# A change to a kernel

A Trainium2 kernel in raw Bass. Each change is traced through the code before it is run; then its result is given, and at the end why.

## The inputs

The reference program's inputs, by name, type and shape:

~~~text
L0_attn_a_x: float32 [16, 256, 128]
L0_attn_a_Wq: float32 [128, 128]
L0_attn_a_bq: float32 [128]
L0_attn_a_Wk: float32 [128, 128]
L0_attn_a_bk: float32 [128]
L0_attn_a_Wv: float32 [128, 128]
L0_attn_a_bv: float32 [128]
L0_attn_a_Wp: float32 [128, 128]
L0_attn_a_bp: float32 [128]
L0_attn_b_Wq: float32 [128, 128]
L0_attn_b_bq: float32 [128]
L0_attn_b_Wk: float32 [128, 128]
L0_attn_b_bk: float32 [128]
L0_attn_b_Wv: float32 [128, 128]
L0_attn_b_bv: float32 [128]
L0_attn_b_Wo: float32 [128, 128]
L0_attn_b_bo: float32 [128]
L0_attn_b_rel_emb: float32 [257, 8]
L0_ffn_gate_weight: float32 [8, 128]
L0_ffn_w1: float32 [8, 512, 128]
L0_ffn_b1: float32 [8, 512]
L0_ffn_w2: float32 [8, 128, 512]
L0_ffn_b2: float32 [8, 128]
~~~

## The kernel

This version passes the check below. Parts that the changes do not touch are left out, as marked.

~~~python
from contextlib import ExitStack
import concourse.bass as bass
from concourse import mybir
F32 = mybir.dt.float32
F16 = mybir.dt.float16
I32 = mybir.dt.int32
ALU = mybir.AluOpType
ACT = mybir.ActivationFunctionType
AX = mybir.AxisListType
P = 128
B, T, D = 16, 256, 128
NT = B * T
TILES = NT // P
HEADS, DH = 16, 8
G = 4
SLOTS = HEADS // G
KH = T // P
NB = 2
PAIRS = B // NB
GT = NB * T
QH = T // 2
QCOLS = NB * HEADS * QH
EXPERTS, HID = 8, 512
HC = HID // P
BLOCKS = NT // 512
GATED = 4 * 128 * 6
EPS = 1e-5
REL = 2 * T - 1
REL_MAX = 128
MROW = 24
MSCALE = 256.0
SCALE = float(DH) ** -0.5
ONE = 2
BLK = 10
class Setup:
    def __init__(self, sem):
        self.x = sem("x")
        self.consts = sem("consts")
        self.weights = sem("weights")
        self.alpha = sem("alpha")
        self.sign = sem("sign")
        self.binar = sem("binar")
        self.tr = sem("tr")
        self.evac = sem("evac")
        self.split = sem("split")
        self.ready = sem("ready")
        self.ones = sem("ones")
# ... lines 48 to 57 left out
        self.high = sem("high")
        self.low = sem("low")
        self.logit = sem("logit")
        self.logit_out = sem("logit_out")
class Attention:
    def __init__(self, sem):
        self.bias = sem("bias")
        self.proj = sem("proj")
        self.evac = sem("evac")
        self.t16 = sem("t16")
        self.split = sem("split")
        self.qm = sem("qm")
        self.v = sem("v")
        self.v_out = sem("v_out")
        self.e = sem("e")
        self.e_high = sem("e_high")
        self.e_low = sem("e_low")
        self.s1 = sem("s1")
        self.s1_used = sem("s1_used")
# ... lines 77 to 93 left out
    def __init__(self, sem):
        self.cnt = sem("cnt")
        self.tot = sem("tot")
        self.step = sem("step")
        self.gate = sem("gate")
# ... lines 99 to 103 left out
        self.gst = sem("gst")
# ... lines 105 to 110 left out
        self.gated = sem("gated")
# ... lines 112 to 115 left out
def network(nc, x, wa, wb, bias_a, bias_b, bv_a, bv_b, bp_a, bp_b, rel, masks, ident, gate, w1, b1, w2, b2, out):
    with ExitStack() as ctx:
        def sb(name, shape, dt):
            return ctx.enter_context(nc.sbuf_tensor(name, shape, dt))
# ... lines 120 to 127 left out
        mask = sb("mask", [P, 2], F32)
# ... lines 129 to 131 left out
        qkb = [sb(f"qkb{n}", [P, 2 * SLOTS], F32) for n in "ab"]
# ... lines 133 to 140 left out
        gt32 = sb("gt32", [P, EXPERTS], F32)
        b1s = sb("b1s", [P, EXPERTS * HC], F32)
        b2s = sb("b2s", [EXPERTS, D], F32)
        share = sb("share", [P, 16384], F16)
        w1h, w1l, w2h, w2l = (share[:, 4096 * n:4096 * n + 4096] for n in range(4))
        qm = [share[:, 8192 * n:8192 * n + 8192] for n in range(2)]
        ks = [sb(f"ks{n}", [P, SLOTS * GT], F16) for n in range(2)]
        qs = sb("qs", [P, SLOTS * GT], F16)
        x32 = sb("x32", [P, 4, 512], F32)
        t16 = sb("t16", [P, 2, 512], F16)
        vp = [sb(f"vp{n}", [P, NB * KH * HEADS * 32], F32) for n in range(2)]
        pt = sb("pt", [P, 4, KH * G * QH], F32)
        rmax = sb("rmax", [P, KH, P], F32)
        r2 = sb("r2", [P, P], F32)
        m3 = sb("m3", [P, 32], F32)
        m3h = sb("m3h", [P, 32], F16)
        osb = sb("osb", [P, SLOTS * QH], F32)
        rden = sb("rden", [P, HEADS], F32)
        asb = sb("asb", [P, P], F32)
        ats = sb("ats", [P, P], F32)
        lg = sb("lg", [P, TILES * EXPERTS], F32)
        cnt = sb("cnt", [P, 3], F16)
        tv = sb("tv", [P, 8], F32)
        ti = sb("ti", [P, 11], I32)
        flags = sb("flags", [P, 3], F32)
        big = sb("big", [P, 32768], F16)
# ... lines 167 to 180 left out
        gst = big[:, 20480:20544].bitcast(F32)
        gtt = big[0:EXPERTS, 20544:21568].bitcast(F32)
        xn = big[:, 28672:30720].bitcast(F32).rearrange("p (a b) -> p a b", a=2)
        zt = big[:, 31232:31744].bitcast(F32)
        junk = [big[:, 31744 + 256 * n:32000 + 256 * n] for n in range(3)]
        ps = ctx.enter_context(nc.psum_tensor("ps", [P, 8, 512], F32))
        def region(u):
            return ps[:, 2 + u % 3, :]
        def sem(phase):
            return lambda name: ctx.enter_context(nc.semaphore(f"{phase}_{name}"))
        su = Setup(sem("setup"))
        LN = [LayerNorm(sem(f"ln{n}")) for n in range(4)]
        AT = [Attention(sem(f"attn{n}")) for n in "ab"]
        TH = [Threshold(sem(f"thr{n}")) for n in range(2)]
        FF = [Experts(sem(f"ffn{n}")) for n in range(2)]
        out_done = ctx.enter_context(nc.semaphore("out_done"))
        block = ctx.enter_context(nc.Block())
        def heads(cols, b, slot):
            return cols.rearrange("p (g b s q) -> p g b s q", g=G, b=NB, s=SLOTS)[:, :, b, slot, :]
        def since(eng, sem, n):
            if not isinstance(n, int) or n > 0:
                eng.wait_ge(sem, n)
        @block.sync
        def _(sp):
# ... lines 205 to 214 left out
            for a in range(2):
# ... lines 216 to 227 left out
                if a == 1:
                    sp.wait_ge(s.s2, 32 * PAIRS)
                    for dst, src in ((raw1, w1), (raw2, w2)):
                        sp.dma_start(dst, src).then_inc(FF[1].raw, 16)
            sp.wait_ge(FF[1].gated, ONE + BLOCKS * EXPERTS)
            for n in range(4):
                sp.dma_start(out[:, 1024 * n:1024 * n + 1024], xs[:, 1024 * n:1024 * n + 1024]).then_inc(out_done, 16)
            sp.wait_ge(out_done, 64)
        QUERIES = range(4)
        KEYS_VALUES = range(4, 10)
        def beside(p, qh, projections, rel_on):
            t, pn = 2 * p + qh + 1, p + 1 + qh
            return [("relative", k, t) for k in range(16)] * rel_on + [("first", k, t) for k in range(16)] \
                + [("maxima", 0, t)] + [("project", k, pn) for k in projections]
        def before(rel_on):
            return [("project", k, 0) for k in range(10)] + [("project", k, 1) for k in QUERIES] \
                + beside(0, -1, [], rel_on)
        def portion(v, part, items, projections):
            n = len(items) - len(projections) - 1
            if v < 6:
                c = 2 * v + part
                return range(n * c // 12, n * (c + 1) // 12 + (c == 11))
            return range(n + 1 + len(projections) * (v - 6) // 2, n + 1 + len(projections) * (v - 5) // 2) if part else []
        def bank(n):
            return ps[:, (0, 1, 5)[n % 3], :]
        def pe_setup(pe):
            pe.wait_ge(su.consts, 176)
            pe.wait_ge(su.weights, 48)
            for k in range(2 * BLK):
                raw = rawa if k < BLK else rawb
                if k == 0:
                    pe.wait_ge(su.binar, 1)
                if k >= 2:
                    pe.wait_ge(su.evac, k - 1)
                kk = k % BLK
                nc.tensor.transpose(ps[:, k % 2, 0:P], raw[:, kk * P:kk * P + P], ident32[:]).then_inc(su.tr, 1)
        def groups(first, rest):
            return [(first, 0), (first, 1)], [(rest, 0), (first, 2), (rest, 1), (first, 3)], [(rest, 6), (rest, 7)]
        def pe_ln(pe, s, logits):
            def transposes(n, j):
                pe.wait_ge(s.normed, n + 1)
                pe.wait_ge(s.normed2, n + 1)
                since(pe, s.low, n - 1)
                for t in range(4):
                    m = nc.tensor.transpose(ps[:, j, t * P:t * P + P], xn[:, j, t * P:t * P + P], ident32[:])
                m.then_inc(s.tr, 1)
            def scores(n, j):
                if not logits:
                    return
                pe.wait_ge(s.low, n + 1)
                for t in range(4):
                    c = (n * 4 + t) * P
                    o = ps[:, 2, bass.ds((n * 4 + t) * EXPERTS, EXPERTS)]
                    nc.tensor.matmul(o, xh[:, bass.ds(c, P)], gth[:], start=True, stop=False)
                    nc.tensor.matmul(o, xh[:, bass.ds(c, P)], gtl[:], start=False, stop=False)
                    m = nc.tensor.matmul(o, xl[:, bass.ds(c, P)], gth[:], start=False, stop=True)
                m.then_inc(s.logit, 1)
# ... lines 285 to 292 left out
        def pe_attn(pe, a):
            s = AT[a]
            rel_on = a == 1
            def left(kind, k, x):
                if kind == "relative":
                    pe.wait_ge(s.e_low, 16 * x + k + 1)
                elif kind == "first":
                    pe.wait_ge(s.s1_used, 16 * x + k + 1)
                elif kind == "maxima":
                    pe.wait_ge(s.m3, x + 1)
                elif k < 8:
                    pe.wait_ge(s.evac, 8 * x + k + 1)
                else:
                    pe.wait_ge(s.v_out, 4 * x + 2 * (k - 7))
# ... lines 307 to 322 left out
            def relative(o, u, p, par, qh):
                kh, qc = u // 8, u % 8
                if u == 0:
                    pe.wait_ge(s.qm, 8 * p + 4 * qh + 4)
                cols = qm[par][:, qh * QCOLS:(qh + 1) * QCOLS]
                for j in range(16):
                    q = qc * 16 + j
                    w0 = T - 1 - (qh * QH + q) + kh * P
                    m = nc.tensor.matmul(o[:, j * 32:j * 32 + 32], relh[:, w0:w0 + P],
                                         cols[:, q:q + (NB * HEADS - 1) * QH + 1:QH], start=True, stop=True)
                m.then_inc(s.e, 1)
            def scores(o, b, slot, kh, par, qh, low):
                o = o.rearrange("p (g q) -> p g q", g=G)
                kcol = slot * GT + b * T + kh * P
                m = nc.tensor.matmul(o, ks[par][:, kcol:kcol + P],
                                     heads(qm[par][:, qh * QCOLS:(qh + 1) * QCOLS], b, slot), start=True, stop=not rel_on)
                if rel_on:
                    e = slice(kh * QCOLS, (kh + 1) * QCOLS)
                    m = nc.tensor.matmul(o, ident16[:], heads(eh[qh][:, e], b, slot), start=False, stop=not low)
                    if low:
                        m = nc.tensor.matmul(o, ident16[:], heads(el[qh][:, e], b, slot), start=False, stop=True)
                return m
            def first_pass(o, w, p, par, qh):
                b, slot, kh = w // 8, w // 2 % 4, w % 2
                if w == 0:
                    pe.wait_ge(s.split, 8 * (p + 1))
                    pe.wait_ge(s.qm, 8 * p + 4 * qh + 4)
                    if rel_on:
                        pe.wait_ge(s.e_high, 16 * (2 * p + qh + 1))
                scores(o, b, slot, kh, par, qh, False).then_inc(s.s1, 1)
            def max_transpose(o, t):
                pe.wait_ge(s.r2, t + 1)
                nc.tensor.transpose(o[:, 0:P], r2[:], ident32[:]).then_inc(s.rt, 1)
            def work(items, n, p, par, qh):
                if n >= 3:
                    left(*items[n - 3])
                kind, k, x = items[n]
                if kind == "project":
                    prep(bank(n), k, x)
                elif kind == "relative":
                    relative(bank(n), k, p, par, qh)
                elif kind == "first":
                    first_pass(bank(n), k, p, par, qh)
                else:
                    max_transpose(bank(n), x)
# ... lines 368 to 393 left out
            def out_transpose(n):
                pe.wait_ge(s.o_copy, n + 1)
                since(pe, s.x_new, n)
                for slot in range(SLOTS):
                    m = nc.tensor.transpose(ps[:, 7, slot * QH:slot * QH + QH], osb[:, slot * QH:slot * QH + QH],
                                            ident32[:])
                m.then_inc(s.ot, 1)
            def back_transpose(n):
                pe.wait_ge(s.a, n + 1)
                nc.tensor.transpose(ps[:, 7, 0:P], asb[:], ident32[:]).then_inc(s.at, 1)
            def project(n):
                pe.wait_ge(s.at_copy, n + 1)
                nc.tensor.matmul(ps[:, 7, 0:P], ats[:], wpt[a][:], start=True, stop=True).then_inc(s.pp, 1)
            def step(p, par, qh, projections, first=False, ahead=True):
                t = 2 * p + qh
                pn, parn, qn = (p, par, 1) if qh == 0 else (p + 1, 1 - par, 0)
                items = beside(p, qh, projections, rel_on)
                for v in range(8):
                    second_pass(v, t, par, qh)
                    if v == 0 and ahead:
                        if qh == 0:
                            pe.wait_ge(s.evac, 8 * PAIRS if isinstance(p, int) and p == PAIRS - 1 else 8 * p + 12)
                        else:
                            pe.wait_ge(s.v_out, 4 * (p + 2))
                    for part in range(2):
                        if part == 0 and not first:
                            if v == 0:
                                pv(7, t - 1, p if qh else p - 1, par if qh else 1 - par)
                            if v == 1:
                                out_transpose(2 * t - 1)
                            if v == 2:
                                back_transpose(2 * t - 1)
                            if v == 3:
                                project(2 * t - 1)
                        if part == 0 and v == 5:
                            out_transpose(2 * t)
                        if part == 1 and v:
                            pv(v - 1, t, p, par)
                        if part == 1 and v == 6:
                            back_transpose(2 * t)
                        if part == 1 and v == 7:
                            project(2 * t)
                        for n in portion(v, part, items, projections) if ahead else []:
                            work(items, n, pn, parn, qn)
            pe.wait_ge(LN[2 * a].low, 8)
            items = before(rel_on)
            for n in range(len(items)):
# ... lines 441 to 455 left out
        def pe_threshold(pe, s):
            pe.wait_ge(s.cnt, 1)
            nc.tensor.matmul(ps[:, 6, 0:1], ones16[:], cnt[:, 0:1], start=True, stop=True).then_inc(s.tot, 1)
            with pe.Fori(0, 15) as i:
                pe.wait_ge(s.cnt, 3 * i + 4)
                nc.tensor.matmul(ps[:, 6, 0:3], ones16[:], cnt[:], start=True, stop=True).then_inc(s.tot, 1)
            pe.wait_ge(s.cnt, 47)
            nc.tensor.matmul(ps[:, 6, 0:1], ones16[:], cnt[:, 0:1], start=True, stop=True).then_inc(s.tot, 1)
        def pe_ffn(pe, s, ln):
            def up(i, e):
                for c in range(HC):
                    n = HC * (EXPERTS * i + e) + c
                    since(pe, s.gelu, ONE + n - HC + 1)
                    w = slice(e * HID + c * P, e * HID + c * P + P)
                    tok = bass.ds(i * 512, 512)
                    nc.tensor.matmul(ps[:, c, :], w1h[:, w], xh[:, tok], start=True, stop=False)
                    nc.tensor.matmul(ps[:, c, :], w1h[:, w], xl[:, tok], start=False, stop=False)
                    nc.tensor.matmul(ps[:, c, :], w1l[:, w], xh[:, tok], start=False, stop=True).then_inc(s.mm1, 1)
            def down(i, e):
                n = EXPERTS * i + e
                hi, lo = ((hh, hl), (hh2, hl2))[e % 2]
                pe.wait_ge(s.low, ONE + HC * (n + 1))
                pe.wait_ge(s.high, HC * (n + 1))
                pe.wait_ge(s.gated, ONE + n - 1)
                for t in range(4):
                    for c in range(HC):
                        h = slice(c * 512 + t * P, c * 512 + t * P + P)
                        w = slice((e * HC + c) * P, (e * HC + c + 1) * P)
                        o = ps[:, 4 + e % 2, t * P:t * P + P]
                        nc.tensor.matmul(o, hi[:, h], w2h[:, w], start=c == 0, stop=False)
                        nc.tensor.matmul(o, hi[:, h], w2l[:, w], start=False, stop=False)
                        m = nc.tensor.matmul(o, lo[:, h], w2h[:, w], start=False, stop=c == HC - 1)
                m.then_inc(s.mm2, 1)
            def tokens(i, last):
                for e in range(1, EXPERTS + 1 - last):
                    up(i + e // EXPERTS, e % EXPERTS)
                    if e == 1:
                        pe.wait_ge(s.gst, i + 1)
                        pe.wait_ge(s.b2_used, ONE + i)
                        for t in range(4):
                            m = nc.tensor.transpose(ps[0:EXPERTS, 6, t * P:t * P + P],
                                                    gst[:, t * EXPERTS:(t + 1) * EXPERTS], ident32[:])
                        m.then_inc(s.gT, 1)
                    if e == 2:
                        pe.wait_ge(s.gTs, i + 1)
                        for t in range(4):
                            m = nc.tensor.matmul(ps[:, 7, t * P:t * P + P], gtt[:, t * P:t * P + P], b2s[:],
                                                 start=True, stop=True)
                        m.then_inc(s.b2, 1)
                    down(i, e - 1)
            pe.wait_ge(ln.low, 8)
            pe.wait_ge(ln.logit_out, 1)
            pe.wait_ge(s.w_high, 2)
# ... lines 509 to 515 left out
        def _(pe):
# ... lines 517 to 528 left out
            pe_ffn(pe, FF[1], LN[3])
        def act_ln(act, s):
            def normalise(n, j):
                since(act, s.tr, n - 1)
                for t in range(2, 4):
                    k = n * 4 + t
                    m = nc.scalar.activation(xn[:, j, t * P:t * P + P], xs[:, bass.ds(k * P, P)], ACT.Identity,
                                             bias=lnv[:, 3, bass.ds(k, 1)], scale=lnv[:, 7, bass.ds(k, 1)])
                m.then_inc(s.normed2, 1)
            def high(n, j):
                act.wait_ge(s.tr, n + 1)
                nc.scalar.activation(xh[:, bass.ds(n * 512, 512)], ps[:, j, :], ACT.Copy).then_inc(s.high, 1)
            act.wait_ge(s.col, 1)
            nc.scalar.activation(lnv[:, 3, :], lnv[:, 2, :], ACT.Sqrt).then_inc(s.sqrt, 1)
            act.wait_ge(s.cols, 1)
            begin, loop, end = groups(normalise, high)
            for stage, n in begin:
                stage(n, n % 2)
            with act.Fori(0, 3) as i:
                for stage, n in loop:
                    stage(2 * i + n, n % 2)
            for stage, n in end:
                stage(n, n % 2)
        def act_attn(act, a):
            s = AT[a]
            rel_on = a == 1
            def evacuate(o, k, p):
                act.wait_ge(s.proj, 8 * p + k + 1)
                since(act, s.split, 8 * p + k - 3)
                nc.scalar.activation(x32[:, k % 4, :], o, ACT.Identity, bias=qkb[a][:, k:k + 1])\
                  .then_inc(s.evac, 1)
            def relative_high(o, u, t, qh):
                kh, qc = u // 8, u % 8
                act.wait_ge(s.e, 16 * t + u + 1)
                if u == 0:
                    since(act, s.s2, 16 * (t - 1))
                src = o.rearrange("p (q n) -> p n q", q=16)
                dst = eh[qh][:, kh * QCOLS:(kh + 1) * QCOLS].rearrange("p (n q) -> p n q", q=QH)[
                    :, :, qc * 16:qc * 16 + 16]
                nc.scalar.activation(dst, src, ACT.Copy).then_inc(s.e_high, 1)
            def work(items, n, qh):
                kind, k, x = items[n]
                if kind == "project" and k < 8:
                    evacuate(bank(n), k, x)
                elif kind == "relative":
                    relative_high(bank(n), k, x, qh)
            def exponential(v, t):
                since(act, s.pv, 8 * t + v - 3)
                for kh in range(KH):
                    u = KH * v + kh
                    act.wait_ge(s.s2, 16 * t + u + 1)
                    nc.scalar.activation(pt[:, v % 4, 512 * kh:512 * kh + 512], region(u), ACT.Exp, scale=SCALE)\
                       .then_inc(s.exp, 1)
            def out_copy(n):
                act.wait_ge(s.pv, 4 * (n + 1))
                since(act, s.ot, n)
                nc.scalar.activation(osb[:], ps[:, 6, :], ACT.Copy).then_inc(s.o_copy, 1)
            def back_copy(n):
                act.wait_ge(s.at, n + 1)
                nc.scalar.activation(ats[:], ps[:, 7, 0:P], ACT.Copy).then_inc(s.at_copy, 1)
            def step(p, par, qh, projections, first=False, ahead=True):
                t = 2 * p + qh
                items = beside(p, qh, projections, rel_on)
                for v in range(8):
                    exponential(v, t)
                    if not first:
                        if v == 0:
                            out_copy(2 * t - 1)
                        if v == 2:
                            back_copy(2 * t - 1)
                    for part in range(2):
                        if part == 1 and v == 4:
                            out_copy(2 * t)
                        if part == 1 and v == 6:
                            back_copy(2 * t)
                        for n in portion(v, part, items, projections) if ahead else []:
                            work(items, n, 1 - qh)
# ... lines 606 to 618 left out
            back_copy(4 * PAIRS - 1)
        def act_ffn(act, s):
            def gelu(i, e):
                for c in range(HC):
                    n = HC * (EXPERTS * i + e) + c
                    act.wait_ge(s.mm1, n + 1)
                    since(act, s.low, ONE + n - HC + 1)
                    nc.scalar.activation(h32[:, c * 512:c * 512 + 512], ps[:, c, :], ACT.Gelu_apprx_tanh,
                                         bias=b1s[:, e * HC + c:e * HC + c + 1]).then_inc(s.gelu, 1)
            gelu(0, 0)
            with act.Fori(0, BLOCKS - 1) as i:
                for e in range(1, EXPERTS + 1):
                    gelu(i + e // EXPERTS, e % EXPERTS)
            for e in range(1, EXPERTS):
                gelu(BLOCKS - 1, e)
        @block.scalar
        def _(act):
            act.wait_ge(su.weights, 48)
            act.wait_ge(su.ones, 5)
            nc.scalar.activation(sg, rawa, ACT.Sign).then_inc(su.sign, 1)
            for n in range(4):
                if n % 2:
                    act.wait_ge(FF[n // 2].raw, 32)
                    act.wait_ge(AT[n // 2].s2, 32 * PAIRS)
                    nc.scalar.activation(w1h, raw1, ACT.Copy).then_inc(FF[n // 2].w_high, 1)
                    nc.scalar.activation(w2h, raw2, ACT.Copy).then_inc(FF[n // 2].w_high, 1)
                act_ln(act, LN[n])
                if n % 2 == 0:
                    act_attn(act, n // 2)
                else:
                    act_ffn(act, FF[n // 2])
        def dve_setup(v):
            nc.vector.memset(vp[0][:], 0.0).then_inc(su.ones, 1)
            nc.vector.memset(vp[1][:], 0.0).then_inc(su.ones, 1)
            nc.vector.memset(ones16[:], 1.0).then_inc(su.ones, 1)
            v.wait_ge(su.ones, 3)
# ... lines 655 to 661 left out
            v.wait_ge(su.alpha, 2)
            nc.vector.tensor_scalar(alpha[:], alpha[:], 1.0 / D, None, ALU.mult).then_inc(su.alpha, 1)
            v.wait_ge(su.sign, 1)
            v.wait_ge(su.alpha, 3)
            nc.vector.tensor_tensor(sg, sg, rawa, ALU.subtract).then_inc(su.alpha, 1)
            v.wait_ge(su.alpha, 4)
            nc.vector.tensor_tensor(rawa, rawa, sg, ALU.add).then_inc(su.alpha, 1)
            v.wait_ge(su.alpha, 5)
            blocks = rawa.rearrange("p (n c) -> p n c", c=P)
# ... lines 671 to 693 left out
            nc.vector.scalar_tensor_tensor(out=relh[:], in0=tmp16[:, 0:REL], scalar=mask[:, 1:2], in1=rawr,
                                           op0=ALU.mult, op1=ALU.add).then_inc(su.split, 1)
        def statistics(k, s):
            nc.vector.bn_stats(stats[:, bass.ds(k, 1), :].rearrange("p a b -> p (a b)"), xs[:, bass.ds(k * P, P)])\
              .then_inc(s.stats, 1)
# ... lines 699 to 701 left out
            def link(m):
                n[0] += 1
                m.then_inc(s.rstd, 1)
                v.wait_ge(s.rstd, n[0])
# ... lines 706 to 724 left out
            def normalise(n, j):
                since(v, s.tr, n - 1)
                for t in range(2):
                    k = n * 4 + t
                    m = nc.vector.tensor_scalar(xn[:, j, t * P:t * P + P], xs[:, bass.ds(k * P, P)],
                                                lnv[:, 0, bass.ds(k, 1)], lnv[:, 7, bass.ds(k, 1)],
                                                ALU.subtract, ALU.mult)
                m.then_inc(s.normed, 1)
            def low(n, j):
                v.wait_ge(s.high, n + 1)
                nc.vector.tensor_tensor(xl[:, bass.ds(n * 512, 512)], ps[:, j, :], xh[:, bass.ds(n * 512, 512)],
                                        ALU.subtract).then_inc(s.low, 1)
# ... lines 737 to 747 left out
        def dve_attn(v, a):
            s = AT[a]
            rel_on = a == 1
            def prep(o, k, p, par):
                if k < 8:
                    if k == 0:
                        since(v, s.qm, 8 * p)
                    if k == 4:
                        since(v, s.s2, 32 * (p - 1))
                    v.wait_ge(s.evac, 8 * p + k + 1)
                    nc.vector.tensor_copy(t16[:, k % 2, :], x32[:, k % 4, :]).then_inc(s.t16, 1)
                    dst, c = (qs, 0) if k < SLOTS else (ks[par], 1)
                    v.wait_ge(s.t16, 8 * p + k + 1)
                    nc.vector.scalar_tensor_tensor(out=dst[:, (k % SLOTS) * GT:(k % SLOTS + 1) * GT],
                                                   in0=t16[:, k % 2, :], scalar=mask[:, c:c + 1], in1=x32[:, k % 4, :],
                                                   op0=ALU.mult, op1=ALU.add).then_inc(s.split, 1)
                else:
                    v.wait_ge(s.v, 2 * p + k - 7)
                    if k == 8:
                        since(v, s.pv, 16 * (p - 1))
                    for j in range(2):
                        t = 2 * (k - 8) + j
                        nc.vector.tensor_tensor(
                            vp[par][:, t * 512:t * 512 + 512].rearrange("p (n c) -> p n c", c=32)[:, :, 0:DH],
                            o[:, j * P:j * P + P].rearrange("p (n c) -> p n c", c=DH),
                            bv[a][:].rearrange("p (n c) -> p n c", c=DH), ALU.add).then_inc(s.v_out, 1)
            def relative_low(o, u, t, qh):
                kh, qc = u // 8, u % 8
                v.wait_ge(s.e_high, 16 * t + u + 1)
                src = o.rearrange("p (q n) -> p n q", q=16)
                hi, lo = (e[qh][:, kh * QCOLS:(kh + 1) * QCOLS].rearrange("p (n q) -> p n q", q=QH)[
                    :, :, qc * 16:qc * 16 + 16] for e in (eh, el))
                nc.vector.tensor_tensor(lo, src, hi, ALU.subtract).then_inc(s.e_low, 1)
            def reduce(o, w, t):
                b, slot, kh = w // 8, w // 2 % 4, w % 2
                v.wait_ge(s.s1, 16 * t + w + 1)
                dst = rmax[:, kh, :].rearrange("p (g b s q) -> p g b s q", g=G, b=NB, s=SLOTS)[:, :, b, slot, :]
                nc.vector.tensor_reduce(dst, o.rearrange("p (g q k) -> p g q k", g=G, k=32), AX.X, ALU.max,
                                        apply_transpose=True).then_inc(s.s1_used, 1)
                if w == 15:
                    v.wait_ge(s.s1_used, 16 * (t + 1))
                    nc.vector.tensor_tensor(r2[:], rmax[:, 0, :], rmax[:, 1, :], ALU.max).then_inc(s.r2, 1)
            def maxima(o, t):
                v.wait_ge(s.rt, t + 1)
                nc.vector.tensor_reduce(m3[:], o[:, 0:P].rearrange("p (k q) -> p q k", k=4), AX.X, ALU.max)\
                  .then_inc(s.m3, 1)
                v.wait_ge(s.m3, t + 1)
                nc.vector.tensor_scalar(m3h[:], m3[:], -1.0 / MSCALE, None, ALU.mult).then_inc(s.m3h, 1)
            def work(items, n, par, qh):
                kind, k, x = items[n]
                if kind == "project":
                    prep(bank(n), k, x, par)
                elif kind == "relative":
                    relative_low(bank(n), k, x, qh)
                elif kind == "first":
                    reduce(bank(n), k, x)
                else:
                    maxima(bank(n), x)
            def normalise(n):
                v.wait_ge(s.ot, n + 1)
                o = ps[:, 7, :].rearrange("p (h c) -> p h c", c=32)
                nc.vector.reciprocal(rden[:].unsqueeze(2), o[:, :, DH:DH + 1]).then_inc(s.rden, 1)
                v.wait_ge(s.rden, n + 1)
                nc.vector.tensor_tensor(asb[:].rearrange("p (h c) -> p h c", c=DH), o[:, :, 0:DH],
                                        rden[:].unsqueeze(2).broadcast_to([P, HEADS, DH]), ALU.mult).then_inc(s.a, 1)
            def residual(n, tile):
                v.wait_ge(s.pp, n + 1)
                xc = xs[:, bass.ds(tile * P, P)]
                nc.vector.tensor_tensor(xc, xc, ps[:, 7, 0:P], ALU.add).then_inc(s.x_new, 1)
            def after(n, tile):
                v.wait_ge(s.x_new, n + 1)
                statistics(tile, LN[2 * a + 1])
            def step(p, par, qh, projections, first=False, ahead=True):
                t = 2 * p + qh
                items = beside(p, qh, projections, rel_on)
                for c in range(8):
                    if not first:
                        if c == 1:
                            normalise(2 * t - 1)
                        if c == 3:
                            residual(2 * t - 1, 4 * (p if qh else p - 1) + 2 + (1 - qh))
                        if c in (0, 4):
                            after(2 * t - 2 + c // 4, 4 * (p if qh else p - 1) + c // 2 + (1 - qh))
                    if c == 5:
                        normalise(2 * t)
                    for part in range(2):
                        for n in portion(c, part, items, projections) if ahead else []:
                            work(items, n, par if qh else 1 - par, 1 - qh)
                    if c == 7:
                        residual(2 * t, 4 * p + qh)
            items = before(rel_on)
            for n in range(len(items)):
                work(items, n, n // 10 % 2 if items[n][0] == "project" else 0, 0)
            v.wait_ge(s.bias, 4)
            step(0, 0, 0, KEYS_VALUES, first=True)
            with v.Fori(0, PAIRS // 2 - 1) as i:
                for par in range(2):
                    step(2 * i + par, par, 1, QUERIES)
                    step(2 * i + par + 1, 1 - par, 0, KEYS_VALUES)
            last = PAIRS - 2
            step(last, 0, 1, [])
            step(last + 1, 1, 0, [])
# ... lines 850 to 854 left out
        def dve_threshold(v, s):
            n = [0]
            def link(m):
                n[0] += 1
                m.then_inc(s.step, 1)
                v.wait_ge(s.step, n[0])
# ... lines 861 to 864 left out
            total = NT * EXPERTS
            nc.vector.tensor_scalar(junk[0], lg[:], 0.0, 0.0, ALU.is_lt, ALU.add, accum_out=cnt[:, 0:1]).then_inc(s.cnt, 1)
            v.wait_ge(s.tot, 1)
            link(nc.vector.tensor_scalar(neg, ps[:, 6, 0:1], float(GATED), None, ALU.is_ge))
            link(nc.vector.tensor_scalar(sgn, neg, -2.0, 1.0, ALU.mult, ALU.add))
            link(nc.vector.tensor_scalar(need, neg, float(2 * GATED - total - 1), float(total - GATED + 1),
                                         ALU.mult, ALU.add))
            link(nc.vector.tensor_scalar(zt, lg[:], sgn, None, ALU.mult))
            link(nc.vector.memset(have, 0))
            for k in range(3):
                link(nc.vector.memset(tv[:, 5 + k:6 + k], float((k + 1) * 2 ** 29)))
            link(nc.vector.tensor_copy(cand, digits))
            base = n[0]
            with v.Fori(0, 15) as i:
                v.wait_ge(s.step, base + 7 * i)
                for k in range(3):
                    nc.vector.tensor_scalar(junk[k], zt, cand[:, k:k + 1].bitcast(F32), 0.0, ALU.is_ge, ALU.add,
                                            accum_out=cnt[:, k:k + 1]).then_inc(s.cnt, 1)
                nc.vector.tensor_scalar(place, digits, 0.25, None, ALU.mult).then_inc(s.step, 1)
                v.wait_ge(s.step, base + 7 * i + 1)
                nc.vector.tensor_tensor(nxt, place, have.broadcast_to([P, 3]), ALU.bitwise_or).then_inc(s.step, 1)
                v.wait_ge(s.tot, i + 2)
                nc.vector.tensor_scalar(flags[:], ps[:, 6, 0:3], need, 0.0, ALU.is_ge, ALU.add, accum_out=reached)\
                  .then_inc(s.step, 1)
                v.wait_ge(s.step, base + 7 * i + 3)
                nc.vector.tensor_scalar(got, reached, digits[:, 0:1], None, ALU.mult).then_inc(s.step, 1)
                v.wait_ge(s.step, base + 7 * i + 4)
                nc.vector.tensor_tensor(cand, nxt, got.broadcast_to([P, 3]), ALU.bitwise_or).then_inc(s.step, 1)
                nc.vector.tensor_tensor(have, have, got, ALU.bitwise_or).then_inc(s.step, 1)
                nc.vector.tensor_scalar(digits, digits, 0.25, None, ALU.mult).then_inc(s.step, 1)
            n[0] = base + 7 * 15
            v.wait_ge(s.step, n[0])
            nc.vector.tensor_scalar(junk[0], zt, cand[:, 1:2].bitcast(F32), 0.0, ALU.is_ge, ALU.add,
                                    accum_out=cnt[:, 0:1]).then_inc(s.cnt, 1)
            v.wait_ge(s.tot, 17)
            link(nc.vector.tensor_scalar(got, ps[:, 6, 0:1], need, None, ALU.is_ge))
            link(nc.vector.tensor_tensor(have, have, got, ALU.bitwise_or))
            link(nc.vector.tensor_scalar(kth, have.bitcast(F32), sgn, None, ALU.mult))
            nc.vector.scalar_tensor_tensor(out=lg[:], in0=lg[:], scalar=kth, in1=lg[:], op0=ALU.is_ge, op1=ALU.mult)\
              .then_inc(s.gate, 1)
            v.wait_ge(s.gate, 1)
        def dve_ffn(v, s, ln):
            def split(i, e):
                n = EXPERTS * i + e
                hi, lo = ((hh, hl), (hh2, hl2))[e % 2]
                v.wait_ge(s.mm2, ONE + n - 1)
                for c in range(HC):
                    v.wait_ge(s.high, HC * n + c + 1)
                    w = slice(c * 512, c * 512 + 512)
                    nc.vector.tensor_tensor(lo[:, w], h32[:, w], hi[:, w], ALU.subtract).then_inc(s.low, 1)
            def gated(i, e):
                v.wait_ge(s.mm2, ONE + EXPERTS * i + e + 1)
                v.wait_ge(s.gated, ONE + EXPERTS * i + e)
                if e == 2:
                    v.wait_ge(s.b2_used, ONE + i + 1)
                for t in range(4):
                    xc = xs[:, bass.ds(i * 512 + t * P, P)]
                    m = nc.vector.scalar_tensor_tensor(out=xc, in0=ps[:, 4 + e % 2, t * P:t * P + P],
                                                       scalar=gst[:, t * EXPERTS + e:t * EXPERTS + e + 1], in1=xc,
                                                       op0=ALU.mult, op1=ALU.add)
                m.then_inc(s.gated, 1)
                if e == EXPERTS - 1 and ln:
                    v.wait_ge(s.gated, ONE + EXPERTS * (i + 1))
                    for t in range(4):
                        statistics(4 * i + t, ln)
            def tokens(i, last):
                v.wait_ge(s.gated, ONE + EXPERTS * i)
                nc.vector.tensor_copy(gst, lg[:, bass.ds(i * 32, 32)]).then_inc(s.gst, 1)
                for e in range(1, EXPERTS + 1 - last):
                    split(i + e // EXPERTS, e % EXPERTS)
                    if e == 1:
                        v.wait_ge(s.gst, i + 1)
                        v.wait_ge(s.gT, i + 1)
                        nc.vector.tensor_copy(gtt, ps[0:EXPERTS, 6, :]).then_inc(s.gTs, 1)
                    gated(i, e - 1)
                    if e == 2:
                        v.wait_ge(s.b2, i + 1)
                        v.wait_ge(s.gated, ONE + EXPERTS * i + 2)
                        xc = xs[:, bass.ds(i * 512, 512)]
                        nc.vector.tensor_tensor(xc, xc, ps[:, 7, :], ALU.add).then_inc(s.b2_used, 1)
            split(0, 0)
            with v.Fori(0, BLOCKS - 1) as i:
                tokens(i, False)
            tokens(BLOCKS - 1, True)
            gated(BLOCKS - 1, EXPERTS - 1)
        @block.vector
        def _(v):
# ... lines 952 to 959 left out
            dve_ln(v, LN[1], True)
            v.wait_ge(LN[1].logit_out, 1)
            dve_threshold(v, TH[0])
            dve_ffn(v, FF[0], LN[2])
            v.wait_ge(FF[0].gated, ONE + BLOCKS * EXPERTS)
            dve_ln(v, LN[2], False)
            dve_attn(v, 1)
            v.wait_ge(AT[1].x_new, TILES)
            dve_ln(v, LN[3], True)
            v.wait_ge(LN[3].logit_out, 1)
            dve_threshold(v, TH[1])
            dve_ffn(v, FF[1], None)
        @block.gpsimd
        def _(pool):
            nc.gpsimd.memset(zero32[:], 0.0).then_inc(su.ready, 1)
            nc.gpsimd.memset(zero16[:], 0.0).then_inc(su.ready, 1)
            for a in range(2):
                s = AT[a]
                if a:
                    pool.wait_ge(FF[0].mm2, ONE + BLOCKS * EXPERTS)
                nc.gpsimd.memset(share[:], 0.0).then_inc(su.ready, 1)
                pool.wait_ge(su.ready, 3 + a)
# ... lines 982 to 995 left out
                blocks(0, 0)
                pool.wait_ge(LN[2 * a].normed, 8)
                pool.wait_ge(LN[2 * a].normed2, 8)
                pool.wait_ge(s.qm, 8)
                for n in range(4):
                    xc = xs[:, 1024 * n:1024 * n + 1024].rearrange("p (t c) -> p t c", c=P)
                    nc.gpsimd.tensor_tensor(xc, xc, bp[a][:].unsqueeze(1).broadcast_to([P, 8, P]), ALU.add)\
                      .then_inc(s.bias, 1)
                pool.wait_ge(s.bias, 4)
                blocks(1, 1)
                with pool.Fori(1, PAIRS // 2) as i:
# ... lines 1007 to 1012 left out
                with pool.Fori(0, BLOCKS) as i:
                    for e in range(EXPERTS):
                        n = EXPERTS * i + e
                        hi = (hh, hh2)[e % 2]
                        pool.wait_ge(f.mm2, ONE + n - 1)
                        for c in range(HC):
                            w = slice(c * 512, c * 512 + 512)
                            pool.wait_ge(f.gelu, ONE + HC * n + c + 1)
                            nc.gpsimd.tensor_tensor(hi[:, w], h32[:, w], zero32[:].broadcast_to([P, 512]), ALU.add)\
                              .then_inc(f.high, 1)
def kernel(**inputs):
# ... lines 1024 to 1027 left out
    def heads_rows(w):
        n = w.shape[1]
        r = w.reshape(SLOTS, G, DH, n)
        z = np.zeros((SLOTS, G, DH, n), w.dtype)
        return np.concatenate([r, r, r, z], axis=2).reshape(SLOTS, P, n).transpose(1, 0, 2)
    def weights(pre, last):
        q, k, v, p = (g[f"{pre}_W{n}"] for n in ("q", "k", "v", last))
        blocks = [heads_rows(q), heads_rows(k), v[:, None, :], p[:, None, :]]
        return np.ascontiguousarray(np.concatenate(blocks, axis=1).reshape(P, BLK * P))
    def qk_bias(pre):
        q = heads_rows(g[f"{pre}_bq"][:, None])[:, :, 0]
        k = heads_rows(g[f"{pre}_bk"][:, None])[:, :, 0].copy()
        k[MROW::32, :] = MSCALE
        return np.ascontiguousarray(np.concatenate([q, k], axis=1))
# ... lines 1042 to 1045 left out
    rel = np.tile(np.concatenate([rel, rel, rel, np.zeros_like(rel)], axis=0), (G, 1))
    arrays = {
# ... lines 1048 to 1050 left out
        "bv_a": np.tile(g["L0_attn_a_bv"][None, :], (P, 1)), "bv_b": np.tile(g["L0_attn_b_bv"][None, :], (P, 1)),
        "bp_a": np.tile(g["L0_attn_a_bp"][None, :], (P, 1)), "bp_b": np.tile(g["L0_attn_b_bo"][None, :], (P, 1)),
# ... lines 1053 to 1061 left out
    for name in list(arrays):
        arrays[name] = np.ascontiguousarray(arrays[name])
        args.append(nc.dram_tensor(name, arrays[name].shape, F32, kind="ExternalInput").ap())
    args.append(nc.dram_tensor("out", (P, NT), F32, kind="ExternalOutput").ap())
# ... lines 1066 to 1070 left out
~~~

## The check

Each version is built for the chip and then run in the instruction-level simulator with its race detector on. The run must end, and the outputs must be finite and agree with the reference within bounds. A version can fail by a data race, a semaphore race, a deadlock, NaN or inf, wrong values, a read of memory that it has not written, or a refusal by the build. The simulator fills memory that was never written with NaN and refuses most reads of bytes that still belong to an earlier tile.

## Change 1, to the kernel above

~~~diff
--- before.py
+++ after.py
@@ -64,7 +64,6 @@
         self.bias = sem("bias")
         self.proj = sem("proj")
         self.evac = sem("evac")
-        self.t16 = sem("t16")
         self.split = sem("split")
         self.qm = sem("qm")
         self.v = sem("v")
@@ -147,7 +146,7 @@
         ks = [sb(f"ks{n}", [P, SLOTS * GT], F16) for n in range(2)]
         qs = sb("qs", [P, SLOTS * GT], F16)
         x32 = sb("x32", [P, 4, 512], F32)
-        t16 = sb("t16", [P, 2, 512], F16)
+        t16 = sb("t16", [P, 4, 512], F16)
         vp = [sb(f"vp{n}", [P, NB * KH * HEADS * 32], F32) for n in range(2)]
         pt = sb("pt", [P, 4, KH * G * QH], F32)
         rmax = sb("rmax", [P, KH, P], F32)
@@ -240,8 +239,7 @@
             return [("relative", k, t) for k in range(16)] * rel_on + [("first", k, t) for k in range(16)] \
                 + [("maxima", 0, t)] + [("project", k, pn) for k in projections]
         def before(rel_on):
-            return [("project", k, 0) for k in range(10)] + [("project", k, 1) for k in QUERIES] \
-                + beside(0, -1, [], rel_on)
+            return [("project", k, 0) for k in range(10)] + beside(0, -1, [], rel_on) + [("project", k, 1) for k in QUERIES]
         def portion(v, part, items, projections):
             n = len(items) - len(projections) - 1
             if v < 6:
@@ -489,14 +487,14 @@
             def tokens(i, last):
                 for e in range(1, EXPERTS + 1 - last):
                     up(i + e // EXPERTS, e % EXPERTS)
-                    if e == 1:
+                    if e == 2:
                         pe.wait_ge(s.gst, i + 1)
                         pe.wait_ge(s.b2_used, ONE + i)
                         for t in range(4):
                             m = nc.tensor.transpose(ps[0:EXPERTS, 6, t * P:t * P + P],
                                                     gst[:, t * EXPERTS:(t + 1) * EXPERTS], ident32[:])
                         m.then_inc(s.gT, 1)
-                    if e == 2:
+                    if e == 3:
                         pe.wait_ge(s.gTs, i + 1)
                         for t in range(4):
                             m = nc.tensor.matmul(ps[:, 7, t * P:t * P + P], gtt[:, t * P:t * P + P], b2s[:],
@@ -555,6 +553,7 @@
             def evacuate(o, k, p):
                 act.wait_ge(s.proj, 8 * p + k + 1)
                 since(act, s.split, 8 * p + k - 3)
+                nc.scalar.activation(t16[:, k % 4, :], o, ACT.Identity, bias=qkb[a][:, k:k + 1])
                 nc.scalar.activation(x32[:, k % 4, :], o, ACT.Identity, bias=qkb[a][:, k:k + 1])\
                   .then_inc(s.evac, 1)
             def relative_high(o, u, t, qh):
@@ -637,12 +636,12 @@
             act.wait_ge(su.ones, 5)
             nc.scalar.activation(sg, rawa, ACT.Sign).then_inc(su.sign, 1)
             for n in range(4):
+                act_ln(act, LN[n])
                 if n % 2:
                     act.wait_ge(FF[n // 2].raw, 32)
                     act.wait_ge(AT[n // 2].s2, 32 * PAIRS)
                     nc.scalar.activation(w1h, raw1, ACT.Copy).then_inc(FF[n // 2].w_high, 1)
                     nc.scalar.activation(w2h, raw2, ACT.Copy).then_inc(FF[n // 2].w_high, 1)
-                act_ln(act, LN[n])
                 if n % 2 == 0:
                     act_attn(act, n // 2)
                 else:
@@ -755,11 +754,9 @@
                     if k == 4:
                         since(v, s.s2, 32 * (p - 1))
                     v.wait_ge(s.evac, 8 * p + k + 1)
-                    nc.vector.tensor_copy(t16[:, k % 2, :], x32[:, k % 4, :]).then_inc(s.t16, 1)
                     dst, c = (qs, 0) if k < SLOTS else (ks[par], 1)
-                    v.wait_ge(s.t16, 8 * p + k + 1)
                     nc.vector.scalar_tensor_tensor(out=dst[:, (k % SLOTS) * GT:(k % SLOTS + 1) * GT],
-                                                   in0=t16[:, k % 2, :], scalar=mask[:, c:c + 1], in1=x32[:, k % 4, :],
+                                                   in0=t16[:, k % 4, :], scalar=mask[:, c:c + 1], in1=x32[:, k % 4, :],
                                                    op0=ALU.mult, op1=ALU.add).then_inc(s.split, 1)
                 else:
                     v.wait_ge(s.v, 2 * p + k - 7)
@@ -837,7 +834,7 @@
                         residual(2 * t, 4 * p + qh)
             items = before(rel_on)
             for n in range(len(items)):
-                work(items, n, n // 10 % 2 if items[n][0] == "project" else 0, 0)
+                work(items, n, items[n][2], 0)
             v.wait_ge(s.bias, 4)
             step(0, 0, 0, KEYS_VALUES, first=True)
             with v.Fori(0, PAIRS // 2 - 1) as i:
@@ -875,23 +872,24 @@
                 link(nc.vector.memset(tv[:, 5 + k:6 + k], float((k + 1) * 2 ** 29)))
             link(nc.vector.tensor_copy(cand, digits))
             base = n[0]
-            with v.Fori(0, 15) as i:
-                v.wait_ge(s.step, base + 7 * i)
-                for k in range(3):
-                    nc.vector.tensor_scalar(junk[k], zt, cand[:, k:k + 1].bitcast(F32), 0.0, ALU.is_ge, ALU.add,
-                                            accum_out=cnt[:, k:k + 1]).then_inc(s.cnt, 1)
-                nc.vector.tensor_scalar(place, digits, 0.25, None, ALU.mult).then_inc(s.step, 1)
-                v.wait_ge(s.step, base + 7 * i + 1)
-                nc.vector.tensor_tensor(nxt, place, have.broadcast_to([P, 3]), ALU.bitwise_or).then_inc(s.step, 1)
-                v.wait_ge(s.tot, i + 2)
-                nc.vector.tensor_scalar(flags[:], ps[:, 6, 0:3], need, 0.0, ALU.is_ge, ALU.add, accum_out=reached)\
-                  .then_inc(s.step, 1)
-                v.wait_ge(s.step, base + 7 * i + 3)
-                nc.vector.tensor_scalar(got, reached, digits[:, 0:1], None, ALU.mult).then_inc(s.step, 1)
-                v.wait_ge(s.step, base + 7 * i + 4)
-                nc.vector.tensor_tensor(cand, nxt, got.broadcast_to([P, 3]), ALU.bitwise_or).then_inc(s.step, 1)
-                nc.vector.tensor_tensor(have, have, got, ALU.bitwise_or).then_inc(s.step, 1)
-                nc.vector.tensor_scalar(digits, digits, 0.25, None, ALU.mult).then_inc(s.step, 1)
+            with v.Fori(0, 5) as i:
+                for r in (3 * i, 3 * i + 1, 3 * i + 2):
+                    v.wait_ge(s.step, base + 7 * r)
+                    for k in range(3):
+                        nc.vector.tensor_scalar(junk[k], zt, cand[:, k:k + 1].bitcast(F32), 0.0, ALU.is_ge, ALU.add,
+                                                accum_out=cnt[:, k:k + 1]).then_inc(s.cnt, 1)
+                    nc.vector.tensor_scalar(place, digits, 0.25, None, ALU.mult).then_inc(s.step, 1)
+                    v.wait_ge(s.step, base + 7 * r + 1)
+                    nc.vector.tensor_tensor(nxt, place, have.broadcast_to([P, 3]), ALU.bitwise_or).then_inc(s.step, 1)
+                    v.wait_ge(s.tot, r + 2)
+                    nc.vector.tensor_scalar(flags[:], ps[:, 6, 0:3], need, 0.0, ALU.is_ge, ALU.add, accum_out=reached)\
+                      .then_inc(s.step, 1)
+                    v.wait_ge(s.step, base + 7 * r + 3)
+                    nc.vector.tensor_scalar(got, reached, digits[:, 0:1], None, ALU.mult).then_inc(s.step, 1)
+                    v.wait_ge(s.step, base + 7 * r + 4)
+                    nc.vector.tensor_tensor(cand, nxt, got.broadcast_to([P, 3]), ALU.bitwise_or).then_inc(s.step, 1)
+                    nc.vector.tensor_tensor(have, have, got, ALU.bitwise_or).then_inc(s.step, 1)
+                    nc.vector.tensor_scalar(digits, digits, 0.25, None, ALU.mult).then_inc(s.step, 1)
             n[0] = base + 7 * 15
             v.wait_ge(s.step, n[0])
             nc.vector.tensor_scalar(junk[0], zt, cand[:, 1:2].bitcast(F32), 0.0, ALU.is_ge, ALU.add,
@@ -915,7 +913,9 @@
             def gated(i, e):
                 v.wait_ge(s.mm2, ONE + EXPERTS * i + e + 1)
                 v.wait_ge(s.gated, ONE + EXPERTS * i + e)
-                if e == 2:
+                if e == 0:
+                    v.wait_ge(s.gst, i + 1)
+                if e == 3:
                     v.wait_ge(s.b2_used, ONE + i + 1)
                 for t in range(4):
                     xc = xs[:, bass.ds(i * 512 + t * P, P)]
@@ -932,14 +932,13 @@
                 nc.vector.tensor_copy(gst, lg[:, bass.ds(i * 32, 32)]).then_inc(s.gst, 1)
                 for e in range(1, EXPERTS + 1 - last):
                     split(i + e // EXPERTS, e % EXPERTS)
-                    if e == 1:
-                        v.wait_ge(s.gst, i + 1)
+                    if e == 2:
                         v.wait_ge(s.gT, i + 1)
                         nc.vector.tensor_copy(gtt, ps[0:EXPERTS, 6, :]).then_inc(s.gTs, 1)
                     gated(i, e - 1)
-                    if e == 2:
+                    if e == 3:
                         v.wait_ge(s.b2, i + 1)
-                        v.wait_ge(s.gated, ONE + EXPERTS * i + 2)
+                        v.wait_ge(s.gated, ONE + EXPERTS * i + 3)
                         xc = xs[:, bass.ds(i * 512, 512)]
                         nc.vector.tensor_tensor(xc, xc, ps[:, 7, :], ALU.add).then_inc(s.b2_used, 1)
             split(0, 0)
~~~

### Trace

1. Hunks in order.
 (a) `Attention` loses semaphore `t16`.
 (b) `t16` grows from `[P, 2, 512]` to `[P, 4, 512]` F16, 2 KiB to 4 KiB per partition.
 (c) `before` puts the four `("project", k, 1)` items after the relative/first/maxima items; this touches banks 0, 1, 5.
 (d) PE `tokens`: the gate transposes (bank 6) go to `e == 2`, the b2 matmul (bank 7) to `e == 3`.
 (e) `evacuate` gains an activation into `t16[:, k % 4, :]`, without an increment.
 (f) `act_ln` runs before the `w1h`/`w2h` copies.
 (g) `prep` on Vector loses the `t16` copy, its increment and its wait.
 (h) Vector's `before` loop passes `items[n][2]` as par.
 (i) The threshold loop is 5 trips of 3 rounds.
 (j) `gated` and Vector `tokens` move their gst, gT, b2 and b2_used steps.

2. (b, e, g) The writer of `t16[:, k % 4]` is now ScalarE, and the reader is the split on VectorE after `v.wait_ge(s.evac, 8 * p + k + 1)`. Does evac cover the first activation, which has no increment? It is issued directly before the x32 activation on the same engine. The Trainium skill's tensor-engine page calls ScalarE's queue strict FIFO, and its PSUM page says that an engine's attached increment fires on completion. The two are independent of each other, and `normalise` in `act_ln` already publishes two activations with one increment on the last. Evac therefore stands for both writes.

3. Reuse of a `t16` slot: at p=0, k=4 the guard is `since(act, s.split, 1)`, so split 0, the reader of slot 0, is done. At k=7 it is split ≥ 4, which frees slot 3. At p=1, k=0 it is split ≥ 5, and slot 0's last reader was k=4, the fifth split. The guard precedes both activations. With only two slots this would break, but there are four. Values: `t16` is fp16 of psum+bias computed in fp32, the same rounding as fp16 of `x32`. A narrow output is legal because the destination is SBUF. PSUM reuse: PE's `left` waits on evac, which follows both reads of the bank.

4. Space: growth is 2 KiB and many allocations are left out (lines 120 to 140), so no total can be formed. The removed semaphore's remaining printed uses are all gone.

5. (c) Bank ring in `before`, rel_on false: n=0..9 project pair 0, n=10..25 first, n=26 maxima, n=27..30 project pair 1. At n=27, `left(*items[24])` waits s1_used 15; n=28 waits s1_used 16; n=29 waits `left("maxima")`, m3 ≥ 1; n=30 waits evac 9. Each reuse is guarded. With rel_on, the maxima item is n=42 and the projects 43..46, with the same pattern.

6. Does the next ring start safely? `step(0, 0, 0)` restarts at n=0 with no `left` for three items. Its guard at v=0 is evac `8 * p + 12` = 12, and the last items are now pair 1's k=0..3, whose final evac is 8+4 = 12. That covers the last three banks directly. The earlier maxima bank was already waited at n=29. Middle trip: step(p-1, 1) projects queries of pair p+1, evac 8p+12, the same form.

7. Could the new order deadlock? First items wait split ≥ 8 and qm ≥ 4, both from pair 0. Vector's pair-1 k=0 waits qm ≥ 8, Pool's `blocks(0, 0)`; formerly that wait stood before every first item on Vector, so qm 8 cannot need the first pass. Pool's `blocks(1, 1)` comes after qm 8. ScalarE's pair-1 evacuate waits proj 9 and split 5. No cycle appears. PE's and ScalarE's calls of `work` in `before` are left out; their printed bodies pass `prep(bank(n), k, x)` and `evacuate(bank(n), k, x)` without par.

8. (h) `items[n][2]` is 0 or 1 for project and t=0 for the rest. Under the old formula n=27 would give par 0; par matters in `prep` only for k ≥ 4, which are pair 0's, par 0. This agrees with pair parity.

9. (d, j) First trip i=0 of `tokens`. PE: up(0,1), down(0,0); up(0,2), wait gst ≥ 1 and b2_used ≥ 2, transposes, gT=1, down(0,1); up(0,3), wait gTs ≥ 1, b2=1, down(0,2). Vector: gst copy, split(0,1), gated(0,0) waiting gst ≥ 1; split(0,2), wait gT 1, `gtt`, gTs=1, gated(0,1); split(0,3), gated(0,2), wait b2 1 and gated ≥ ONE+3, add, b2_used=3; gated(0,3) waits b2_used ≥ 3.
 Is there a cycle at e=2? gT needs up(0,2), which needs gelu of expert 1, which needs low of expert 0; all come before Vector's gT wait. At e=3 PE's gTs comes before gated(0,1), with nothing circular.

10. Hazards there. The xs add follows three gated updates (ONE+8i+3) and precedes the fourth, which waits for it. The pointer scalar `gst` read in gated(i,0) has its wait at `if e == 0`. Gst overwrite at i+1: Vector has waited gT i+1, and gated ≥ ONE+8(i+1). Bank 6 rewrite at i+1 and bank 7 rewrite follow b2_used ≥ ONE+i+1, and PE had also waited gTs. `gtt` rewrite follows the b2 wait. On the last block e runs 1..7, so e=3 is included and i=7 behaves alike.

11. (f) `act_ln` no longer stands behind raw and s2. Which buffers did that protect? `xn` lies in `big`, perhaps over relative tiles read by the second pass. But ScalarE's last `exponential` already waits s2 up to 32·PAIRS, and act_ln's writes follow `s.col`/`s.cols`, which Vector gives for LN[3] after `x_new` ≥ TILES. The s2 wait on the copies is thus already met.

12. Does anything act_ln needs wait on w_high? Printed users are PE's `pe.wait_ge(s.w_high, 2)` in `pe_ffn`, after `ln.low`. The LN objects have no w_high in the printed calls, and Vector's printed order for LN[3] has none. `raw1`/`raw2` placement is left out. The threshold scratch `zt`/`junk` at 31232 and up can now run beside the copies. Whether raw reaches there is not shown; two 16 KiB fp32 raws fit below `gst` at 20480. The first `gelu` follows the copies in ScalarE's order.

13. (i) Rounds r=0,1,2 for i=0, 6,7,8 for i=2, 12,13,14 for i=4: waits `base + 7*r`, `tot ≥ r+2`. PE still does 15 trips waiting cnt 3i+4. Per round there are seven step and three cnt increments, ending at base+105 as before. The expressions are affine in the register, like `16 * t + u` elsewhere.

14. Weighing: no printed line yields a fault. The riskiest new access is the unincremented ScalarE write of `t16` read by VectorE, closed by `v.wait_ge(s.evac, 8 * p + k + 1)` behind the next activation in FIFO order. The residue is the unseen raw layout and the 2 KiB of growth. The forecast is a pass.

Verdict before the run: it passes the check (chance of passing: 84 in 100).

### Result

The version passed the check.

## Why change 1 passed

A near version failed with a data race:

~~~text
RaceCondition: Single-core race (core 0)
READ(big) without proper synchronization with prior op WRITE(big) which is DVE instruction #858, but this READ is only synchronized with DVE instructions through #857.
Prior Instruction I-14337 : DVE TensorCopy out=[dt.float32@big_set+10240:[[16384, 128], [1, 32]]] in=[dt.float32@lg_set:R[DVE_tmp_14342][[256, 128], [1, 32]]]  update:S[ffn0_gst]++1
[cut]
~~~

From that version to this one (the hunks that bear on the fault; one other is left out):

~~~diff
--- before.py
+++ after.py
@@ -913,4 +914,6 @@
                 v.wait_ge(s.mm2, ONE + EXPERTS * i + e + 1)
                 v.wait_ge(s.gated, ONE + EXPERTS * i + e)
+                if e == 0:
+                    v.wait_ge(s.gst, i + 1)
                 if e == 3:
                     v.wait_ge(s.b2_used, ONE + i + 1)
@@ -931,5 +934,4 @@
                     split(i + e // EXPERTS, e % EXPERTS)
                     if e == 2:
-                        v.wait_ge(s.gst, i + 1)
                         v.wait_ge(s.gT, i + 1)
                         nc.vector.tensor_copy(gtt, ps[0:EXPERTS, 6, :]).then_inc(s.gTs, 1)
~~~

The edit could most easily have broken at the pointer scalar `gst[:, t * EXPERTS + e:t * EXPERTS + e + 1]` that `gated(i, 0)` reads. `tokens` writes `gst` with a Vector `tensor_copy` at its start. The gate transposes and the `gtt` copy moved to `e == 2`, while `gated(i, 0)` still runs at `e == 1`. The new `if e == 0:` with `v.wait_ge(s.gst, i + 1)` sits in front of that read.

The near version kept its only Vector wait on `gst` under `if e == 2:` in `tokens`, after `gated(i, 0)`. Its message names the write, a DVE TensorCopy into `big` that updates `ffn0_gst`, and a read synchronised only through the instruction before it. The message is cut before it names the reader; likely it is `gated(0, 0)`.

The rule comes from the Trainium skill's Vector-engine page: the DRAIN does not make a same-engine read-after-write safe, and a `[P,1]` scalar operand can be read stale. That page also measured that one intervening Vector op removed the staleness. Four `split` instructions stand between here, so whether the near version would go wrong on a chip is not run and unclear. The message shows that the checker demands proper synchronization for this pair, a wait or an explicit drain.

The trace in hindsight. The forecast was right. Steps 9 and 10 decided it: they place the wait on gst before `gated(0,0)` and name the `if e == 0` line. Step 14 instead ranked the `t16` write as riskiest, which step 2 closes by ScalarE's FIFO order and the increment on the following activation.

The bank ring, the evac count of 12, the b2_used value of 3 and base+105 all recount.

Step 7 rests on the left-out `blocks`, step 11 on the left-out parts of `dve_ln` and a guess about `xn`, and step 12 on the unprinted place of `raw1` and `raw2`. The pass settles these doubts, and step 4's space doubt, for the simulator and the build only.

To carry over. When a block that holds a semaphore wait is moved to a later loop trip, list every access that the wait also covered, overwrites and pointer scalars on the same Vector engine included, and check that each still has before it a wait or an explicit drain that covers the earlier access.
